# A change to a kernel

A Trainium2 kernel in raw Bass. Each change is traced through the code before it is run; then its result is given, and at the end why.

## The inputs

The reference program's inputs, by name, type and shape:

~~~text
dense_ctx: float32 [1024, 16]
ids: int32 [1024, 32]
tbl_0: float32 [1250, 64]
tbl_1: float32 [125000, 64]
tbl_2: float32 [1250, 64]
tbl_3: float32 [12500, 64]
tbl_4: float32 [12500, 64]
tbl_5: float32 [12500, 64]
tbl_6: float32 [1000, 64]
tbl_7: float32 [1250, 64]
tbl_8: float32 [125000, 64]
tbl_9: float32 [125000, 64]
tbl_10: float32 [1250, 64]
tbl_11: float32 [1000, 64]
tbl_12: float32 [1250, 64]
tbl_13: float32 [12500, 64]
tbl_14: float32 [1000, 64]
tbl_15: float32 [1250, 64]
tbl_16: float32 [1250, 64]
tbl_17: float32 [1000, 64]
tbl_18: float32 [12500, 64]
tbl_19: float32 [1000, 64]
tbl_20: float32 [1000, 64]
tbl_21: float32 [12500, 64]
tbl_22: float32 [1250, 64]
tbl_23: float32 [12500, 64]
tbl_24: float32 [1000, 64]
tbl_25: float32 [1250, 64]
tbl_26: float32 [1250, 64]
tbl_27: float32 [1000, 64]
tbl_28: float32 [1250, 64]
tbl_29: float32 [1250, 64]
tbl_30: float32 [1250, 64]
tbl_31: float32 [1250, 64]
W_top1: float32 [208, 512]
b_top1: float32 [512]
W_top2: float32 [512, 256]
b_top2: float32 [256]
W_top3: float32 [256, 1]
L0_rec_W0: float32 [128, 1024]
L0_rec_b0: float32 [128]
L0_rec_W1: float32 [128, 2048]
L0_rec_b1: float32 [128]
~~~

## The kernel

This version passes the check below. Lines that stand in the diff are not repeated here, as marked.

~~~python
from contextlib import ExitStack
import concourse.bass as bass
from concourse import mybir
F32 = mybir.dt.float32
F32R = mybir.dt.float32r
I32 = mybir.dt.int32
ALU = mybir.AluOpType
ACT = mybir.ActivationFunctionType
AX = mybir.AxisListType
P = 128
B = 1024
F = 32
D = 64
O = 128
H = O // 2
DENSE = 16
H1, H2 = 512, 256
BC = B // P
DPC = 4
C = DPC * P
# ... lines 21 to 33 stand in the diff
        def sb(name, shape, dt=F32):
            return ctx.enter_context(nc.sbuf_tensor(name, shape, dt))
        def ps(name, shape):
            return ctx.enter_context(nc.psum_tensor(name, shape, F32))
        def sem(name):
# ... lines 39 to 85 stand in the diff
        p_x = ps("p_x", [P, C])
        ids_loaded = sem("ids_loaded")
        w_loaded = sem("w_loaded")
        top_loaded = sem("top_loaded")
        gathered = [sem(f"gathered{i}") for i in range(BC)]
        emb_ready = sem("emb_ready")
        pool_made = sem("pool_made")
        ident_ready = sem("ident_ready")
        consts_ready = sem("consts_ready")
        w0_added = sem("w0_added")
        w0_folded = sem("w0_folded")
        w_turned = sem("w_turned")
# ... lines 98 to 103 stand in the diff
        quad_ready = sem("quad_ready")
        x4_ready = sem("x4_ready")
        selected = sem("selected")
        z_ready = sem("z_ready")
        contracted = sem("contracted")
        out0_ready = sem("out0_ready")
        hid_ready = sem("hid_ready")
        direct_ready = sem("direct_ready")
        direct_used = sem("direct_used")
        rel1_ready = sem("rel1_ready")
        rel1_used = sem("rel1_used")
        dense_turned = sem("dense_turned")
        feat_cleared = sem("feat_cleared")
        feat_ready = sem("feat_ready")
        top_mm = sem("top_mm")
        top_act = sem("top_act")
        stored = sem("stored")
        block = ctx.enter_context(nc.Block())
# ... lines 122 to 157 stand in the diff
        def _(sp):
            sp.dma_start(ids_sb[:, :, :], ids.rearrange("(c p) f -> p c f", p=P)).then_inc(ids_loaded, 16)
            sp.dma_start(w0_sb, w0).then_inc(w_loaded, 16)
            sp.dma_start(w1_sb, w1).then_inc(w_loaded, 16)
            sp.dma_start(b0_sb[:, :], b0.rearrange("(p a) -> p a", a=1)).then_inc(w_loaded, 16)
            sp.dma_start(b1_sb[:, :], b1.rearrange("(p a) -> p a", a=1)).then_inc(w_loaded, 16)
# ... lines 164 to 177 stand in the diff
            sp.wait_ge(stored, 16)
        @block.gpsimd
        def _(pool):
            def gather(c):
                for f in range(F):
                    pool.indirect_dma_start(
                        emb[:, c * F + f, :], None, tables[f],
                        bass.IndirectOffsetOnAxis(ap=ids_sb[:, c, f:f + 1], axis=0),
                    ).then_inc(gathered[c], 16)
            made = [0]
            def after(ins):
                made[0] += 1
                ins.then_inc(pool_made, 1)
                pool.wait_ge(pool_made, made[0])
            pool.wait_ge(ids_loaded, 16)
            gather(0)
            after(pool.memset(ident[:, :], 0.0))
            pool.affine_select(out=ident[:, :], in_=ident[:, :], compare_op=ALU.not_equal, fill=1.0, base=0,
                               pattern=[[-1, P]], channel_multiplier=1).then_inc(ident_ready, 1)
            after(pool.memset(fold[:, :], 0.0))
            for base in range(F, -P, -F):
                after(pool.affine_select(out=fold[:, :], in_=fold[:, :], compare_op=ALU.not_equal, fill=1.0,
                                         base=base, pattern=[[-1, 2 * F]], channel_multiplier=1))
            pool.tensor_copy(fold[:, 0:1], fold[:, 0:1]).then_inc(ident_ready, 1)
            for c in range(BC):
                if c + 1 < BC:
# ... lines 204 to 228 stand in the diff
            def copy_x4(t):
                act.wait_ge(quad_ready, t + 1)
# ... lines 231 to 269 stand in the diff
            relu_out1(T - 1, (T - 1) % 2)
            done = 0
            act.wait_ge(top_loaded, 16 * (TOP_LOADS - 1))
            for half in range(2):
                cols = slice(half * C, (half + 1) * C)
                for k in range(H1 // P):
                    done += 1
                    act.wait_ge(top_mm, done)
                    nc.scalar.activation(h1_sb[:, k, cols], top_bank(done - 1), ACT.Relu,
                                         bias=bt1_sb[:, k:k + 1]).then_inc(top_act, 1)
            for half in range(2):
                cols = slice(half * C, (half + 1) * C)
                for k in range(H2 // P):
                    done += 1
                    act.wait_ge(top_mm, done)
                    nc.scalar.activation(h2_sb[:, k, cols], top_bank(done - 1), ACT.Relu,
                                         bias=bt2_sb[:, k:k + 1]).then_inc(top_act, 1)
            for half in range(2):
                done += 1
                act.wait_ge(top_mm, done)
                nc.scalar.copy(y_sb[:, half * C:(half + 1) * C],
                               top_bank(done - 1)[0:1, :]).then_inc(top_act, 1)
# ... lines 292 to 298 stand in the diff
            for s in range(SHIFTS):
                nc.vector.tensor_copy(rot_r[:, s, :], fold[:, s + 1:s + 1 + F])
            nc.vector.tensor_copy(rep_r[:, :, :],
                                  fold[:, 0:F].unsqueeze(1).to_broadcast([P, 4, F])).then_inc(consts_ready, 1)
            dve.wait_ge(w_loaded, 16 * W_LOADS)
            v = w0_sb.rearrange("p (i j) -> p i j", j=F)
            nc.vector.tensor_tensor(w0_sym.rearrange("p (i j) -> p i j", j=F), v,
                                    w0_sb.rearrange("p (i j) -> p j i", j=F), ALU.add).then_inc(w0_added, 1)
# ... lines 307 to 386 stand in the diff
                                    acc0[H:P, :, :].rearrange("p c (d b) -> p c b d", b=P),
                                    AX.X, ALU.add).then_inc(feat_ready, 1)
            for half in range(2):
                dve.wait_ge(dense_turned, half + 1)
                nc.vector.tensor_copy(feat_a[0:DENSE, half * C:(half + 1) * C],
                                      p_out0[0:DENSE, :] if half == 0 else p_x[0:DENSE, :]).then_inc(feat_ready, 1)
            nc.vector.tensor_reduce(feat_b[:, :].rearrange("p (c b) -> p c b", b=P),
                                    acc1[:, :, :].rearrange("p c (d b) -> p c b d", b=P),
                                    AX.X, ALU.add).then_inc(feat_ready, 1)
        @block.tensor
# ... lines 397 to 406 stand in the diff
                        src = w0_pair[:, 4 * a:4 * a + 4, :].rearrange("p s i -> p (s i)")
                    else:
                        j = 4 * (n - 2) + a
# ... lines 410 to 421 stand in the diff
                last.then_inc(transposed, 1)
            def quadruple(t, p):
# ... lines 424 to 496 stand in the diff
                if c % 4 == 3:
                    last.then_inc(dense_turned, 1)
            pe.wait_ge(feat_ready, 4)
            done = 0
            for half in range(2):
                cols = slice(half * C, (half + 1) * C)
                for k in range(H1 // P):
                    if done >= 4:
                        pe.wait_ge(top_act, done - 3)
                    nc.tensor.matmul(top_bank(done), wt1a[:, k * P:(k + 1) * P], feat_a[:, cols], start=True, stop=False)
                    nc.tensor.matmul(top_bank(done), wt1b[:, k * P:(k + 1) * P], feat_b[:, cols], start=False,
                                     stop=True).then_inc(top_mm, 1)
                    done += 1
            for half in range(2):
                cols = slice(half * C, (half + 1) * C)
                for k in range(H2 // P):
                    pe.wait_ge(top_act, max(done - 3, 4 * (half + 1)))
                    for q in range(H1 // P):
                        last = nc.tensor.matmul(top_bank(done), wt2_sb[:, q, k * P:(k + 1) * P], h1_sb[:, q, cols],
                                                start=(q == 0), stop=(q == H1 // P - 1))
                    last.then_inc(top_mm, 1)
                    done += 1
            for half in range(2):
                cols = slice(half * C, (half + 1) * C)
                pe.wait_ge(top_act, max(done - 3, 8 + 2 * (half + 1)))
                for q in range(H2 // P):
                    last = nc.tensor.matmul(top_bank(done)[0:1, :], wt3_sb[:, q:q + 1], h2_sb[:, q, cols],
                                            start=(q == 0), stop=(q == H2 // P - 1))
                last.then_inc(top_mm, 1)
                done += 1
_FIRST = ["dense_ctx", "ids"]
_TABLES = [f"tbl_{i}" for i in range(F)]
_REST = ["L0_rec_W0", "L0_rec_b0", "L0_rec_W1", "L0_rec_b1", "W_top1", "b_top1", "W_top2", "b_top2", "W_top3"]
def kernel(**inputs):
    import numpy as np
    import concourse.bacc as bacc
    from concourse.bass_utils import run_bass_kernel_spmd
    nc = bacc.Bacc("TRN2", target_bir_lowering=False, num_devices=1)
    arrays, aps = {}, {}
    for name in _FIRST + _TABLES + _REST:
        a = np.ascontiguousarray(inputs[name])
        arrays[f"in_{name}"] = a
        aps[name] = nc.dram_tensor(f"in_{name}", a.shape, mybir.dt.from_np(a.dtype), kind="ExternalInput").ap()
    out = nc.dram_tensor("out_y", (B, 1), F32, kind="ExternalOutput").ap()
    cin_tower(nc, aps["dense_ctx"], aps["ids"], [aps[n] for n in _TABLES], *[aps[n] for n in _REST], out)
    return run_bass_kernel_spmd(nc, [arrays], core_ids=[0]).results[0]["out_y"]
~~~

## The check

Each version is built for the chip and then run in the instruction-level simulator with its race detector on. The run must end, and the outputs must be finite and agree with the reference within bounds. A version can fail by a data race, a semaphore race, a deadlock, NaN or inf, wrong values, a read of memory that it has not written, or a refusal by the build. The simulator fills memory that was never written with NaN and refuses most reads of bytes that still belong to an earlier tile.

## Change 1, to the kernel above

~~~diff
--- before.py
+++ after.py
@@ -21,13 +21,30 @@
 GPB = D // DPC
 T = BC * GPB
 SHIFTS = F // 2
-SLOTS = [("L1", 0), ("L1", 1), ("L1", 2), ("L0", 0), ("L1", 3),
-         ("L0", 1), ("L1", 4), ("L1", 5), ("L1", 6), ("L1", 7)]
+SLOTS = [("L1", 0), ("L1", 1), ("L0", 0), ("L1", 2), ("L0", 1),
+         ("L1", 3), ("L1", 4), ("L1", 5), ("L1", 6), ("L1", 7)]
 NS = len(SLOTS)
-LAG = 3
+LAG = 5
+LOW_LAG = 2
 NZ = 5
-S_OUT1 = (SLOTS.index(("L1", 7)) + LAG) - NS
-S_OUT0 = SLOTS.index(("L0", 1)) + LAG
+PLAIN = 16
+LATE = 5
+WHO_FIRST = "NVNVVNVNVN"
+WHO = "GVGGVGVGVG"
+def slots_of(t):
+    if isinstance(t, int) and t < 0:
+        return [s for s in range(NS) if SLOTS[s][0] == "L0"]
+    if isinstance(t, int) and t == T - 1:
+        return [s for s in range(NS) if SLOTS[s][0] == "L1"]
+    return list(range(NS))
+def who(t, s, first):
+    return (WHO_FIRST if (t < PLAIN if isinstance(t, int) else first) else WHO)[s]
+def count(which, t, s, first):
+    if isinstance(t, int):
+        return sum(who(u, v, None) in which for u in range(-1, t + 1) for v in slots_of(u) if u < t or v <= s)
+    t0 = 0 if first else PLAIN
+    each = sum(w in which for w in (WHO_FIRST if first else WHO))
+    return t * each + (count(which, t0, s, None) - t0 * each)
 def cin_tower(nc, dense, ids, tables, w0, b0, w1, b1, wt1, bt1, wt2, bt2, wt3, out):
     ctx = ExitStack()
     with ctx:
@@ -39,47 +56,56 @@
             return ctx.enter_context(nc.semaphore(name))
         emb = sb("emb", [P, BC * F, D])
         ids_sb = sb("ids_sb", [P, BC, F], I32)
-        stage_hi = sb("stage_hi", [P, DPC, F], F32R)
-        stage_lo = sb("stage_lo", [P, DPC, F], F32R)
         stage = sb("stage", [P, DPC, 2, 2, F], F32R)
         xhl = sb("xhl", [P, 2, C], F32R)
         x4 = sb("x4", [P, C])
-        zsq = sb("zsq", [P, C])
+        sq = sb("sq", [P, C])
+        sq_r = sb("sq_r", [P, C], F32R)
         z = sb("z", [P, NZ, 2, C])
+        z_hi = sb("z_hi", [P, NZ, 2, C], F32R)
+        z_lo = sb("z_lo", [P, NZ, 2, C], F32R)
         hid2 = sb("hid2", [P, 2, C])
         direct = sb("direct", [P, C])
         rel1 = sb("rel1", [P, 2, C])
-        acc0 = sb("acc0", [P, BC, C])
-        acc1 = sb("acc1", [P, BC, C])
+        acc0 = sb("acc0", [P, BC, C // 2])
+        acc1 = sb("acc1", [P, BC, C // 2])
         ident = sb("ident", [P, P])
         ident_r = sb("ident_r", [P, P], F32R)
-        fold = sb("fold", [P, 2 * F])
         sel_r = sb("sel_r", [P, F, H], F32R)
         rot_r = sb("rot_r", [P, SHIFTS, F], F32R)
         rep_r = sb("rep_r", [P, 4, F], F32R)
         w0_t = sb("w0_t", [P, SHIFTS // 4, O])
-        w0_sq_t = sb("w0_sq_t", [P, O])
+        w0_hi = sb("w0_hi", [P, SHIFTS // 4, O], F32R)
+        w0_lo = sb("w0_lo", [P, SHIFTS // 4, O], F32R)
+        w1_hi = sb("w1_hi", [P, F // 2, O], F32R)
+        w1_lo = sb("w1_lo", [P, F // 2, O], F32R)
+        w0_sq = sb("w0_sq", [P, O])
+        w0_sq_r = sb("w0_sq_r", [P, O], F32R)
         w1_t = sb("w1_t", [P, F // 2, O])
         b0_sb = sb("b0_sb", [P, 1])
         b1_sb = sb("b1_sb", [P, 1])
-        wt2_sb = sb("wt2_sb", [P, H1 // P, H2])
         wt3_sb = sb("wt3_sb", [P, H2 // P])
         bt1_sb = sb("bt1_sb", [P, H1 // P])
         bt2_sb = sb("bt2_sb", [P, H2 // P])
         wt1a = sb("wt1a", [P, H1])
-        wt1b = sb("wt1b", [P, H1])
         scr = z[:, :, :, :].rearrange("p a b c -> p (a b c)")
         w0_sb, w0_sym = scr[:, 0:F * F], scr[:, F * F:2 * F * F]
         w0_pair = scr[:, 2 * F * F:2 * F * F + SHIFTS * F].rearrange("p (s i) -> p s i", i=F)
         w0_diag = scr[:, 3 * F * F:3 * F * F + P].rearrange("p (r i) -> p r i", i=F)
-        w1_sb = acc1[:, 0:4, :].rearrange("p a b -> p (a b)")
-        w1_mh = acc1[:, 4:8, :].rearrange("p a b -> p (a b)")
+        fold = scr[:, 4 * F * F:4 * F * F + 2 * F]
+        w1_sb = acc1[:, :, :].rearrange("p a b -> p (a b)")
+        w1_mh = acc0[:, :, :].rearrange("p a b -> p (a b)")
         top = emb[:, :, :].rearrange("p a d -> p (a d)")
         feat_a, feat_b = top[:, 0:B], top[:, B:2 * B]
         h1_sb = top[:, 2 * B:2 * B + 4 * B].rearrange("p (k b) -> p k b", b=B)
         h2_sb = top[:, 6 * B:8 * B].rearrange("p (k b) -> p k b", b=B)
         y_sb = top[0:1, 8 * B:9 * B]
-        dense_sb = sb("dense_sb", [P, BC, DENSE])
+        off = LATE * F * D
+        wt1b = top[:, off:off + H1]
+        off += H1
+        wt2_sb = top[:, off:off + H1 // P * H2].rearrange("p (k n) -> p k n", n=H2)
+        off += H1 // P * H2
+        dense_sb = top[:, off:off + BC * DENSE].rearrange("p (c f) -> p c f", f=DENSE)
         pair = [ps(f"pair{i}", [P, 2, C]) for i in range(2)]
         p_out1 = ps("p_out1", [P, 2, C])
         p_out0 = ps("p_out0", [P, C])
@@ -98,6 +124,11 @@
         w_copied = sem("w_copied")
         acc_cleared = sem("acc_cleared")
         hi_staged = sem("hi_staged")
+        w_split = sem("w_split")
+        sq_ready = sem("sq_ready")
+        zh_ready = sem("zh_ready")
+        zl_vector = sem("zl_vector")
+        zl_pool = sem("zl_pool")
         staged = sem("staged")
         transposed = sem("transposed")
         xhl_ready = sem("xhl_ready")
@@ -122,36 +153,42 @@
         def steps(eng, step):
             step(0)
             step(1)
-            with eng.Fori(1, T // 2 - 1, 1) as i:
-                step(2 * i, 0)
-                step(2 * i + 1, 1)
+            with eng.Fori(1, PLAIN // 2, 1) as i:
+                step(2 * i, 0, True)
+                step(2 * i + 1, 1, True)
+            step(PLAIN)
+            step(PLAIN + 1)
+            with eng.Fori(PLAIN // 2 + 1, T // 2 - 1, 1) as i:
+                step(2 * i, 0, False)
+                step(2 * i + 1, 1, False)
             step(T - 2)
             step(T - 1)
-        def is_last(t):
-            return isinstance(t, int) and t == T - 1
         def has(t, k):
             return not isinstance(t, int) or 0 <= t + k < T
-        TURNS = 1 + SHIFTS // 4 + F // 2
-        BATCHES = [(0, 1), (1, 4), (5, 4), (9, 4), (13, 4), (17, 4)]
+        BATCHES = [1, 4, 4, 4, 4, 4]
         TOP_ACTS = 2 * (H1 // P) + 2 * (H2 // P) + 2
         def turned(n):
             return pair[n % 2][:, 0, :]
         TOP_BANKS = [pair[0][:, 0, :], pair[0][:, 1, :], pair[1][:, 0, :], pair[1][:, 1, :]]
         def top_bank(n):
             return TOP_BANKS[n % 4]
-        ZBASE = 2
-        def slot_number(t, s):
-            if isinstance(t, int) and t == T - 1:
-                return ZBASE + t * NS + [i for i, x in enumerate(SLOTS) if x[0] == "L1"].index(s)
-            return ZBASE + t * NS + s
-        def slot_buffer(t, p, s):
+        def pos(t, s):
             if isinstance(t, int):
-                return slot_number(t, s) % NZ
-            return (ZBASE + s + p * NS) % NZ
-        def slot_bank(t, s):
-            if isinstance(t, int):
-                return slot_number(t, s) % 2
-            return (ZBASE + s) % 2
+                return count("NVG", t, s, None) - 1
+            return t * NS + (pos(0, s))
+        def at(t, p, s, n):
+            return pos(t, s) % n if isinstance(t, int) else (p * NS + pos(0, s)) % n
+        def lagged(t, p, first, n, lag):
+            slots = slots_of(t)
+            if n >= lag:
+                return t, p, first, slots[n - lag]
+            if not has(t, -1):
+                before = [(-1, 1, None, s) for s in slots_of(-1)]
+                k = len(before) - lag + n
+                return before[k] if k >= 0 else None
+            return t - 1, 1 - p, first, NS - lag + n
+        def rest(t, p, lag):
+            return [(t, p, None, s) for s in slots_of(t)[-lag:]]
         W_LOADS = 4
         TOP_LOADS = 9
         @block.sync
@@ -164,14 +201,15 @@
             sp.wait_ge(feat_cleared, 1)
             sp.dma_start(wt1a[0:DENSE, :], wt1[O + H:O + H + DENSE, :]).then_inc(top_loaded, 16)
             sp.dma_start(wt1a[H:P, :], wt1[0:H, :]).then_inc(top_loaded, 16)
-            sp.dma_start(wt1b[:, :], wt1[H:H + O, :]).then_inc(top_loaded, 16)
-            sp.dma_start(wt2_sb[:, :, :], wt2.rearrange("(k p) n -> p k n", p=P)).then_inc(top_loaded, 16)
             sp.dma_start(wt3_sb[:, :], wt3.rearrange("(k p) n -> p (k n)", p=P),
                          allow_slow_non_contiguous=True).then_inc(top_loaded, 16)
             sp.dma_start(bt1_sb[:, :], bt1.rearrange("(k p) -> p k", p=P),
                          allow_slow_non_contiguous=True).then_inc(top_loaded, 16)
             sp.dma_start(bt2_sb[:, :], bt2.rearrange("(k p) -> p k", p=P),
                          allow_slow_non_contiguous=True).then_inc(top_loaded, 16)
+            sp.wait_ge(staged, (LATE + 1) * GPB)
+            sp.dma_start(wt1b[:, :], wt1[H:H + O, :]).then_inc(top_loaded, 16)
+            sp.dma_start(wt2_sb[:, :, :], wt2.rearrange("(k p) n -> p k n", p=P)).then_inc(top_loaded, 16)
             sp.dma_start(dense_sb[:, :, :], dense.rearrange("(c p) f -> p c f", p=P)).then_inc(top_loaded, 16)
             sp.wait_ge(top_act, TOP_ACTS)
             sp.dma_start(out.rearrange("b a -> a b"), y_sb).then_inc(stored, 16)
@@ -204,25 +242,46 @@
                     gather(c + 1)
                 pool.wait_ge(gathered[c], 16 * F)
                 pool.sem_inc(emb_ready, 1)
+            def low_part(t, p, first, s):
+                if who(t, s, first) != "G":
+                    return
+                pool.wait_ge(zh_ready, count("VG", t, s, first))
+                buf = at(t, p, s, NZ)
+                pool.tensor_tensor(z_lo[:, buf, :, :], z[:, buf, :, :], z_hi[:, buf, :, :],
+                                   ALU.subtract).then_inc(zl_pool, 1)
+            def step(t, p=None, first=None):
+                p = t % 2 if p is None else p
+                for s in slots_of(t):
+                    low_part(t, p, first, s)
+            step(PLAIN)
+            step(PLAIN + 1)
+            with pool.Fori(PLAIN // 2 + 1, T // 2 - 1, 1) as i:
+                step(2 * i, 0, False)
+                step(2 * i + 1, 1, False)
+            step(T - 2)
+            step(T - 1)
         @block.scalar
         def _(act):
             act.wait_ge(w_loaded, 16 * W_LOADS)
-            for n, (first, count) in enumerate(BATCHES):
+            for n in range(len(BATCHES)):
                 act.wait_ge(w_turned, n + 1)
-                src = turned(n)[:, 0:count * O]
+                width = BATCHES[n] * O
                 if n == 0:
-                    dst = w0_sq_t[:, :]
+                    full, high = w0_sq[:, :], w0_sq_r[:, :]
                 elif n == 1:
-                    dst = w0_t[:, :, :].rearrange("p a b -> p (a b)")
+                    full, high = (w[:, :, :].rearrange("p a b -> p (a b)") for w in (w0_t, w0_hi))
                 else:
-                    dst = w1_t[:, 4 * (n - 2):4 * (n - 1), :].rearrange("p a b -> p (a b)")
-                nc.scalar.copy(dst, src).then_inc(w_copied, 1)
+                    full, high = (w[:, 4 * (n - 2):4 * (n - 1), :].rearrange("p a b -> p (a b)")
+                                  for w in (w1_t, w1_hi))
+                nc.scalar.copy(full, turned(n)[:, 0:width]).then_inc(w_copied, 1)
+                nc.scalar.copy(high, turned(n)[:, 0:width]).then_inc(w_copied, 1)
             def stage_high(t):
                 act.wait_ge(emb_ready, t // GPB + 1)
                 if not isinstance(t, int) or t > 0:
-                    act.wait_ge(staged, 2 * t)
-                src = emb[:, bass.ds((t // GPB) * F, F), bass.ds((t % GPB) * DPC, DPC)]
-                nc.scalar.copy(stage_hi[:, :, :].rearrange("p d f -> p f d"), src).then_inc(hi_staged, 1)
+                    act.wait_ge(transposed, t)
+                src = emb[:, bass.ds((t // GPB) * F, F), bass.ds((t % GPB) * DPC, DPC)].rearrange("p f d -> p d f")
+                nc.scalar.copy(stage[:, :, :, 0, :],
+                               src.unsqueeze(2).to_broadcast([P, DPC, 2, F])).then_inc(hi_staged, 1)
             def copy_xhl(t, p):
                 act.wait_ge(transposed, t + 1)
                 nc.scalar.copy(xhl[:, p, :], p_x[:, :]).then_inc(xhl_ready, 1)
@@ -231,39 +290,54 @@
                 if not isinstance(t, int) or t > 0:
                     act.wait_ge(out0_ready, t)
                 nc.scalar.copy(x4[:, :], p_x[:, :]).then_inc(x4_ready, 1)
-                nc.scalar.activation(zsq[:, :], p_x[:, :], ACT.Square).then_inc(x4_ready, 1)
+                nc.scalar.activation(sq[:, :], p_x[:, :], ACT.Square).then_inc(x4_ready, 1)
+                act.wait_ge(x4_ready, 2 * (t + 1))
+                nc.scalar.copy(sq_r[:, :], sq[:, :]).then_inc(x4_ready, 1)
             def relu_out0(t, p):
                 act.wait_ge(out0_ready, t + 1)
                 if not isinstance(t, int) or t > 1:
-                    act.wait_ge(z_ready, ZBASE + (t - 1) * NS)
+                    act.wait_ge(z_ready, pos(t - 2, NS - 1) + 1)
                 nc.scalar.activation(hid2[0:H, p, :], p_out0[0:H, :], ACT.Relu,
                                      bias=b0_sb[0:H, :]).then_inc(hid_ready, 1)
                 nc.scalar.activation(hid2[H:P, p, :], p_out0[0:H, :], ACT.Relu,
                                      bias=b0_sb[0:H, :]).then_inc(hid_ready, 1)
                 if not isinstance(t, int) or t > 0:
-                    act.wait_ge(direct_used, t)
+                    act.wait_ge(direct_used, 2 * t)
                 nc.scalar.activation(direct[H:P, :], p_out0[H:P, :], ACT.Relu,
                                      bias=b0_sb[H:P, :]).then_inc(direct_ready, 1)
             def relu_out1(t, p):
-                act.wait_ge(contracted, slot_number(t, NS - 1) + 1)
+                act.wait_ge(contracted, pos(t, NS - 1) + 1)
                 if not isinstance(t, int) or t > 1:
-                    act.wait_ge(rel1_used, t - 1)
+                    act.wait_ge(rel1_used, 2 * (t - 1))
                 nc.scalar.activation(rel1[:, p, :], p_out1[:, p, :], ACT.Relu,
                                      bias=b1_sb[:, :]).then_inc(rel1_ready, 1)
+            def high_part(t, p, first, s):
+                if who(t, s, first) == "N":
+                    return
+                act.wait_ge(z_ready, pos(t, s) + 1)
+                if not isinstance(t, int) or pos(t, s) >= NZ:
+                    act.wait_ge(contracted, pos(t, s) + 1 - NZ)
+                buf = at(t, p, s, NZ)
+                nc.scalar.copy(z_hi[:, buf, :, :], z[:, buf, :, :]).then_inc(zh_ready, 1)
             stage_high(0)
             copy_xhl(0, 0)
             copy_x4(0)
+            for s in slots_of(-1):
+                high_part(-1, 1, None, s)
             stage_high(1)
             relu_out0(0, 0)
-            def step(t, p=None):
+            def step(t, p=None, first=None):
                 p = t % 2 if p is None else p
                 if has(t, 1):
                     copy_xhl(t + 1, 1 - p)
-                    copy_x4(t + 1)
-                if has(t, -1):
-                    relu_out1(t - 1, 1 - p)
-                if has(t, 2):
-                    stage_high(t + 2)
+                for n, s in enumerate(slots_of(t)):
+                    high_part(t, p, first, s)
+                    if n == 0 and has(t, 1):
+                        copy_x4(t + 1)
+                    if n == LAG - 1 and has(t, -1):
+                        relu_out1(t - 1, 1 - p)
+                    if n == 6 and has(t, 2):
+                        stage_high(t + 2)
                 if has(t, 1):
                     relu_out0(t + 1, 1 - p)
             steps(act, step)
@@ -292,7 +366,6 @@
         @block.vector
         def _(dve):
             nc.vector.memset(wt1a[:, :], 0.0).then_inc(feat_cleared, 1)
-            nc.vector.memset(acc0[:, :, :], 0.0).then_inc(acc_cleared, 1)
             dve.wait_ge(ident_ready, 2)
             nc.vector.tensor_copy(ident_r[:, :], ident[:, :])
             nc.vector.tensor_copy(sel_r[:, :, :], fold[:, 0:F].unsqueeze(2).to_broadcast([P, F, H]))
@@ -307,80 +380,105 @@
             nc.vector.tensor_copy(w1_mh.rearrange("p (m h) -> p m h", h=H),
                                   w1_sb.rearrange("p (h m) -> p m h", m=F))
             for r in range(4):
-                nc.vector.tensor_scalar(w0_diag[:, r, :], w0_sb[:, 0:F * F:F + 1], 0.25, None, ALU.mult)
+                nc.vector.tensor_scalar(w0_diag[:, r, :], w0_sb[:, 0:F * F:F + 1], 1.0, None, ALU.mult)
             dve.wait_ge(w0_added, 1)
             for s in range(1, SHIFTS + 1):
                 scale = 0.5 if s == SHIFTS else 1.0
                 split = F - s
                 nc.vector.tensor_scalar(w0_pair[:, s - 1, 0:split], w0_sym[:, s:s + (F + 1) * (split - 1) + 1:F + 1],
                                         scale, None, ALU.mult)
-                at = (F + 1) * split + s - F
+                start = (F + 1) * split + s - F
                 last = nc.vector.tensor_scalar(w0_pair[:, s - 1, split:F],
-                                               w0_sym[:, at:at + (F + 1) * (s - 1) + 1:F + 1],
+                                               w0_sym[:, start:start + (F + 1) * (s - 1) + 1:F + 1],
                                                scale, None, ALU.mult)
             last.then_inc(w0_folded, 1)
+            for n in range(len(BATCHES)):
+                dve.wait_ge(w_copied, 2 * (n + 1))
+                if n == 0:
+                    for q in (1, 3):
+                        rows = slice(q * F, (q + 1) * F)
+                        last = nc.vector.tensor_tensor(w0_sq_r[rows, :], w0_sq[rows, :], w0_sq_r[rows, :],
+                                                       ALU.subtract)
+                elif n == 1:
+                    last = nc.vector.tensor_tensor(w0_lo[:, :, :], w0_t[:, :, :], w0_hi[:, :, :], ALU.subtract)
+                else:
+                    k = slice(4 * (n - 2), 4 * (n - 1))
+                    last = nc.vector.tensor_tensor(w1_lo[:, k, :], w1_t[:, k, :], w1_hi[:, k, :], ALU.subtract)
+                last.then_inc(w_split, 1)
             def stage_low(t):
                 dve.wait_ge(hi_staged, t + 1)
-                if not isinstance(t, int) or t > 0:
-                    dve.wait_ge(transposed, t)
-                src = emb[:, bass.ds((t // GPB) * F, F), bass.ds((t % GPB) * DPC, DPC)]
-                for hl in range(2):
-                    for copy in range(2):
-                        dst = stage[:, :, copy, hl, :].rearrange("p d f -> p f d")
-                        hi = stage_hi[:, :, :].rearrange("p d f -> p f d")
-                        if hl == 0:
-                            last = nc.vector.tensor_copy(dst, hi)
-                        else:
-                            last = nc.vector.tensor_tensor(dst, src, hi, ALU.subtract)
-                last.then_inc(staged, 2)
-            def multiply(g, buf, bank, other):
+                src = emb[:, bass.ds((t // GPB) * F, F), bass.ds((t % GPB) * DPC, DPC)].rearrange("p f d -> p d f")
+                nc.vector.tensor_tensor(stage[:, :, :, 1, :], src.unsqueeze(2).to_broadcast([P, DPC, 2, F]),
+                                        stage[:, :, :, 0, :], ALU.subtract).then_inc(staged, 1)
+            def squares_low(t):
+                dve.wait_ge(x4_ready, 3 * (t + 1))
+                nc.vector.tensor_tensor(sq_r[H:P, :], sq[H:P, :], sq_r[H:P, :], ALU.subtract).then_inc(sq_ready, 1)
+            def multiply(t, p, first, s, other):
+                g = pos(t, s)
                 dve.wait_ge(selected, g + 1)
-                if not isinstance(g, int) or g >= NZ:
+                if not isinstance(t, int) or g >= NZ:
                     dve.wait_ge(contracted, g + 1 - NZ)
-                nc.vector.tensor_tensor(z[:, buf, :, :], pair[bank][:, :, :],
+                nc.vector.tensor_tensor(z[:, at(t, p, s, NZ), :, :], pair[at(t, p, s, 2)][:, :, :],
                                         other.unsqueeze(1).to_broadcast([P, 2, C]),
                                         ALU.mult).then_inc(z_ready, 1)
+            def low_part(entry):
+                if entry is None or who(entry[0], entry[3], entry[2]) != "V":
+                    return
+                t, p, first, s = entry
+                dve.wait_ge(zh_ready, count("VG", t, s, first))
+                buf = at(t, p, s, NZ)
+                nc.vector.tensor_tensor(z_lo[:, buf, :, :], z[:, buf, :, :], z_hi[:, buf, :, :],
+                                        ALU.subtract).then_inc(zl_vector, 1)
+            def add_up(t, acc, src, used):
+                for half in range(2):
+                    if half or not isinstance(t, int) or t > 0:
+                        dve.wait_ge(used, 2 * t + half)
+                    dst = acc[:, bass.ds(t // GPB, 1), :]
+                    nc.vector.tensor_tensor(dst, dst, src[:, half * (C // 2):(half + 1) * (C // 2)].unsqueeze(1),
+                                            ALU.add).then_inc(used, 1)
             def add_direct(t):
                 dve.wait_ge(direct_ready, t + 1)
-                if not isinstance(t, int) or t > 0:
-                    dve.wait_ge(direct_used, t)
-                dst = acc0[H:P, bass.ds(t // GPB, 1), :]
-                nc.vector.tensor_tensor(dst, dst, direct[H:P, :].unsqueeze(1), ALU.add).then_inc(direct_used, 1)
+                add_up(t, acc0[H:P, :, :], direct[H:P, :], direct_used)
             def add_rel1(t, p):
                 dve.wait_ge(rel1_ready, t + 1)
-                if not isinstance(t, int) or t > 0:
-                    dve.wait_ge(rel1_used, t)
-                dst = acc1[:, bass.ds(t // GPB, 1), :]
-                nc.vector.tensor_tensor(dst, dst, rel1[:, p, :].unsqueeze(1), ALU.add).then_inc(rel1_used, 1)
+                add_up(t, acc1[:, :, :], rel1[:, p, :], rel1_used)
             stage_low(0)
-            dve.wait_ge(x4_ready, 2)
-            for q in range(2):
-                multiply(q, q, q, x4[:, :])
+            squares_low(0)
+            for s in slots_of(-1):
+                multiply(-1, 1, None, s, x4[:, :])
+            for s in slots_of(-1):
+                low_part((-1, 1, None, s))
             stage_low(1)
             dve.wait_ge(w_turned, len(BATCHES))
+            nc.vector.memset(acc0[:, :, :], 0.0).then_inc(acc_cleared, 1)
             nc.vector.memset(acc1[:, :, :], 0.0).then_inc(acc_cleared, 1)
             dve.wait_ge(acc_cleared, 2)
-            def step(t, p=None):
+            def step(t, p=None, first=None):
                 p = t % 2 if p is None else p
-                for s, (kind, k) in enumerate(SLOTS):
-                    if kind == "L0" and not has(t, 1):
-                        continue
-                    g = slot_number(t, s)
+                for n, s in enumerate(slots_of(t)):
+                    kind, k = SLOTS[s]
                     if s == 0:
                         dve.wait_ge(hid_ready, 2 * (t + 1))
                     if (kind, k) == ("L0", 0):
-                        dve.wait_ge(x4_ready, 2 * (t + 2))
-                    multiply(g, slot_buffer(t, p, s), slot_bank(t, s), x4[:, :] if kind == "L0" else hid2[:, p, :])
+                        dve.wait_ge(x4_ready, 3 * (t + 2))
+                    multiply(t, p, first, s, x4[:, :] if kind == "L0" else hid2[:, p, :])
+                    entry = lagged(t, p, first, n, LOW_LAG)
+                    if entry is not None and (not isinstance(entry[0], int) or entry[0] >= 0):
+                        low_part(entry)
                     if s == 1:
                         add_direct(t)
-                    if s == 4 and has(t, 2):
+                    if s == 5 and has(t, 1):
+                        squares_low(t + 1)
+                    if s == 7 and has(t, 2):
                         stage_low(t + 2)
-                    if s == 6 and has(t, -1):
+                    if s == LAG + 1 and has(t, -1):
                         add_rel1(t - 1, 1 - p)
             steps(dve, step)
+            for entry in rest(T - 1, (T - 1) % 2, LOW_LAG):
+                low_part(entry)
             add_rel1(T - 1, (T - 1) % 2)
-            dve.wait_ge(rel1_used, T)
-            dve.wait_ge(direct_used, T)
+            dve.wait_ge(rel1_used, 2 * T)
+            dve.wait_ge(direct_used, 2 * T)
             nc.vector.memset(feat_a[:, :], 0.0).then_inc(feat_cleared, 1)
             dve.wait_ge(feat_cleared, 2)
             nc.vector.tensor_reduce(feat_a[H:P, :].rearrange("p (c b) -> p c b", b=P),
@@ -397,10 +495,10 @@
         def _(pe):
             pe.wait_ge(ident_ready, 1)
             pe.wait_ge(w0_folded, 1)
-            for n, (first, count) in enumerate(BATCHES):
+            for n, batch in enumerate(BATCHES):
                 if n >= 2:
-                    pe.wait_ge(w_copied, n - 1)
-                for a in range(count):
+                    pe.wait_ge(w_copied, 2 * (n - 1))
+                for a in range(batch):
                     if n == 0:
                         src = w0_diag.rearrange("p r i -> p (r i)")
                     elif n == 1:
@@ -410,12 +508,13 @@
                         src = w1_mh[:, j * P:(j + 1) * P]
                     last = nc.tensor.transpose(turned(n)[:, a * O:(a + 1) * O], src, ident[:, :])
                 last.then_inc(w_turned, 1)
-            pe.wait_ge(w_copied, len(BATCHES))
+            pe.wait_ge(w_copied, 2 * len(BATCHES))
+            pe.wait_ge(w_split, len(BATCHES))
             pe.wait_ge(consts_ready, 1)
             def transpose_chunk(t):
-                pe.wait_ge(staged, 2 * (t + 1))
+                pe.wait_ge(staged, t + 1)
                 if not isinstance(t, int) or t > 0:
-                    pe.wait_ge(x4_ready, 2 * t)
+                    pe.wait_ge(x4_ready, 3 * t)
                 for d in range(DPC):
                     last = nc.tensor.matmul(p_x[:, d * P:(d + 1) * P], stage[:, d, :, :, :].rearrange("p c l f -> p (c l f)"), ident_r[:, :],
                                             start=True, stop=True)
@@ -424,73 +523,84 @@
                 pe.wait_ge(xhl_ready, t + 1)
                 nc.tensor.matmul(p_x[:, :], rep_r[0:2 * F, :, :].rearrange("p r i -> p (r i)"), xhl[0:2 * F, p, :],
                                  start=True, stop=True).then_inc(quad_ready, 1)
-            def select(g, bank, kind, k, p):
-                if not isinstance(g, int) or g >= 2:
+            def select(t, p, first, s):
+                kind, k = SLOTS[s]
+                g = pos(t, s)
+                px = p if kind == "L1" else 1 - p
+                if not isinstance(t, int) or g >= 2:
                     pe.wait_ge(z_ready, g - 1)
                 for a in range(2):
                     rows = slice(a * 2 * F, (a + 1) * 2 * F)
                     j = 2 * k + a
                     pick = (sel_r[rows, 2 * j:2 * j + 2, :] if kind == "L1" else rot_r[rows, 4 * j:4 * j + 4, :]
                             ).rearrange("p a b -> p (a b)")
-                    last = nc.tensor.matmul(pair[bank][:, a, :], pick, xhl[rows, p, :], start=True, stop=True)
+                    last = nc.tensor.matmul(pair[at(t, p, s, 2)][:, a, :], pick, xhl[rows, px, :],
+                                            start=True, stop=True)
                 last.then_inc(selected, 1)
             def squares(t):
-                pe.wait_ge(x4_ready, 2 * (t + 1))
-                nc.tensor.matmul(p_out0[:, :], w0_sq_t[:, :], zsq[:, :], start=False,
+                pe.wait_ge(sq_ready, t + 1)
+                nc.tensor.matmul(p_out0[:, :], w0_sq_r[:, :], sq_r[:, :], start=False,
                                  stop=True).then_inc(out0_ready, 1)
+            def contract(entry):
+                if entry is None:
+                    return
+                t, p, first, s = entry
+                kind, k = SLOTS[s]
+                if (kind, k) == ("L0", 0) and (not isinstance(t, int) or t >= 0):
+                    pe.wait_ge(direct_ready, t + 1)
+                if (kind, k) == ("L1", 0) and (not isinstance(t, int) or t > 1):
+                    pe.wait_ge(rel1_ready, t - 1)
+                maker = who(t, s, first)
+                if maker == "N":
+                    pe.wait_ge(z_ready, pos(t, s) + 1)
+                else:
+                    pe.wait_ge(zh_ready, count("VG", t, s, first))
+                buf = at(t, p, s, NZ)
+                full, high, low = (w1_t, w1_hi, w1_lo) if kind == "L1" else (w0_t, w0_hi, w0_lo)
+                dst = p_out1[:, p, :] if kind == "L1" else p_out0[:, :]
+                tiles = F // 2 if kind == "L1" else SHIFTS // 4
+                work = []
+                for a in range(2):
+                    j = 2 * k + a
+                    if maker == "N":
+                        work.append((full[:, j, :], z[:, buf, a, :], False))
+                    else:
+                        work += [(high[:, j, :], z_hi[:, buf, a, :], False), (low[:, j, :], z_hi[:, buf, a, :], False)]
+                if maker != "N":
+                    work += [(high[:, 2 * k + a, :], z_lo[:, buf, a, :], a == 0) for a in range(2)]
+                for i, (w, x, needs_low) in enumerate(work):
+                    if needs_low and maker == "V":
+                        pe.wait_ge(zl_vector, count("V", t, s, first))
+                    if needs_low and maker == "G":
+                        pe.wait_ge(zl_pool, count("G", t, s, first))
+                    last = nc.tensor.matmul(dst, w, x, start=(k == 0 and i == 0),
+                                            stop=(kind == "L1" and 2 * k + 2 == tiles and i == len(work) - 1))
+                last.then_inc(contracted, 1)
+                if (kind, k) == ("L0", 1):
+                    squares(t + 1)
             transpose_chunk(0)
             quadruple(0, 0)
-            for q in range(2):
-                select(q, q, "L0", q, 0)
-            def finish(entry, t):
-                dt, s, p, g, buf = entry
-                kind, k = SLOTS[s]
-                tt = t + dt
-                if (kind, k) == ("L0", 0) and (not isinstance(tt, int) or tt >= 0):
-                    pe.wait_ge(direct_ready, tt + 1)
-                if (kind, k) == ("L1", 0) and (not isinstance(tt, int) or tt > 1):
-                    pe.wait_ge(rel1_ready, tt - 1)
-                pe.wait_ge(z_ready, g + 1)
-                for a in range(2):
-                    j = 2 * k + a
-                    if kind == "L1":
-                        last = nc.tensor.matmul(p_out1[:, p, :], w1_t[:, j, :], z[:, buf, a, :],
-                                                start=(j == 0), stop=(j == F // 2 - 1))
-                    else:
-                        last = nc.tensor.matmul(p_out0[:, :], w0_t[:, j, :], z[:, buf, a, :],
-                                                start=(j == 0), stop=False)
-                last.then_inc(contracted, 1)
-                if (kind, k) == ("L0", 1):
-                    squares(tt + 1)
-            def step(t, p=None):
+            for s in slots_of(-1):
+                select(-1, 1, None, s)
+            for s in slots_of(-1):
+                contract((-1, 1, None, s))
+            def step(t, p=None, first=None):
                 p = t % 2 if p is None else p
-                last_step = not has(t, 1)
-                if not last_step:
+                if has(t, 1):
                     transpose_chunk(t + 1)
-                slots = [s for s in range(NS) if not (last_step and SLOTS[s][0] == "L0")]
-                for n, s in enumerate(slots):
-                    if s == 2 and not last_step:
+                for n, s in enumerate(slots_of(t)):
+                    if n == 1 and has(t, 1):
                         quadruple(t + 1, 1 - p)
-                    kind, k = SLOTS[s]
-                    g = slot_number(t, s)
-                    select(g, slot_bank(t, s), kind, k, p if kind == "L1" else 1 - p)
-                    if n >= LAG:
-                        b = slots[n - LAG]
-                        finish((0, b, p, slot_number(t, b), slot_buffer(t, p, b)), t)
-                    elif has(t, -1):
-                        b = NS - LAG + n
-                        gb = g - LAG
-                        bufb = gb % NZ if isinstance(t, int) else (ZBASE + s + p * NS - LAG) % NZ
-                        finish((-1, b, 1 - p, gb, bufb), t)
-                if last_step:
-                    for b in slots[-LAG:]:
-                        finish((0, b, p, slot_number(t, b), slot_buffer(t, p, b)), t)
-            for q in range(2):
-                finish((-1, SLOTS.index(("L0", q)), 1, q, q), 0)
+                    select(t, p, first, s)
+                    entry = lagged(t, p, first, n, LAG)
+                    if entry is not None and (not isinstance(entry[0], int) or entry[0] >= 0):
+                        contract(entry)
             steps(pe, step)
+            for entry in rest(T - 1, (T - 1) % 2, LAG):
+                contract(entry)
             pe.wait_ge(top_loaded, 16 * (TOP_LOADS - 1))
             pe.wait_ge(direct_ready, T)
-            pe.wait_ge(x4_ready, 2 * T)
+            pe.wait_ge(x4_ready, 3 * T)
             for c in range(BC):
                 bank = p_out0 if c < 4 else p_x
                 last = nc.tensor.transpose(bank[0:DENSE, (c % 4) * P:(c % 4 + 1) * P], dense_sb[:, c, :], ident[:, :])
~~~

### Trace

1. Hunks in order.
 - Constants: `SLOTS` reordered, `LAG = 5`, `LOW_LAG`, `PLAIN`, `WHO` strings, `slots_of`, `who`, `count`.
 - Buffers: `stage_hi` and `zsq` go; `sq`, `sq_r`, `z_hi`, `z_lo` and the hi/lo weights come. `acc0`/`acc1` are halved, `fold` moves into `scr`, `w1_mh` into `acc0`, and `wt1b`, `wt2_sb`, `dense_sb` into `emb`.
 - Semaphores: `w_split`, `sq_ready`, `zh_ready`, `zl_vector`, `zl_pool` are new.
 - Index helpers: `pos`, `at`, `lagged`, `rest`; `steps` has two loops.
 - Sync: three late loads behind `staged`.
 - Pool: `low_part` steps.
 - Scalar: weight splits, direct writes of `stage`, three increments of `x4_ready` per chunk, `high_part`.
 - Vector: `acc0` memset moved, weight splits, `squares_low`, `low_part`, `add_up` in halves.
 - Tensor: `contract` with split products, new thresholds.

2. Numbering. `pos(-1,2)=0` and `pos(-1,4)=1`; `pos(0,s)=2+s`; a middle `pos(t,s)=10t+2+s`. The last step starts at 1272 and has 8 L1 slots, ending at 1279. `at` uses p*10 modulo 5 or 2, which is 0, so the symbolic and integer forms agree. Symbolic `count` is anchored at t0=0 or 16; the loops run 2..15 and 18..125, with 16, 17, 126, 127 unrolled. `lagged` at t=16 gives integer 15, at t=18 gives 17. The counts hold.

3. Is there a slot deadlock? At slot g the tensor queue issues `select(g)` after `z_ready >= g-1`, then contracts g-5. `multiply(g)` wants `contracted >= g-4`, which that contract supplies. A V contract needs the high part of g-5 and the low part of g-5; the vector queue issues the latter after `multiply(g-3)`; a G contract takes its low part from the pool queue, and an N contract needs only `z`. All are earlier. No cycle.

4. Reuse of `z`, `z_hi`, `z_lo`. `high_part` waits for `contracted >= pos+1-NZ` before overwriting `z_hi`. A V contract waits for `zl_vector`, a G contract for `zl_pool`, so the readers of `z` and `z_hi` are finished before `contracted` rises. The pool's `z_lo` write sits behind `zh_ready`, hence behind the contract five positions earlier. Ordered.

5. Overlays. `off` starts at 5*32*64 = 10240 floats, and the three buffers end at 11904, inside chunk 5 (10240 to 12288). `staged >= 96` means `stage_low` of t=95 is done, and its `hi_staged` wait covers the scalar reads. `y_sb` ends at 9216, so nothing meets. Eight loads match `16 * (TOP_LOADS - 1)` = 128. `fold` lies at floats 4096 to 4160, in z buffer 4, past `w0_diag`, which ends at 3200; position 4 is the first to write it, well after the constants. The `acc0` memset comes after `w_turned >= 6`, so the transposes have read `w1_mh`.

6. Space in bytes per partition. emb 65536, ids 1024, stage 2048, xhl 4096, x4/sq/sq_r 6144, three z buffers 61440, hid2 4096, direct 2048, rel1 4096, accumulators 16384, idents 1024, sel_r 8192, rot_r 2048, rep_r 512, w0 trio 6144, w1 trio 24576, w0_sq pair 1024, wt1a 2048, small ones 40. The total is 212520. The Trainium skill's SBUF page leaves about 208 KiB, about 212,800 bytes. It fits by about 300 bytes, still positive if the five small buffers are padded to 32 bytes.

7. Weights and accumulators. `w_copied` rises by 2 per batch; the vector waits 2(n+1), the tensor queue 2(n-1) for bank reuse. `add_up` waits `2*t+half` on its own semaphore, and `relu_out0` waits `direct_used >= 2t`. `relu_out1` waits 2(t-1). These thresholds were all doubled consistently. The diagonal scale 1.0 is right: the four row groups carry hi·hi, lo·hi, hi·lo and lo·lo.

8. `x4_ready` now has three increments per chunk. Readers: `transpose_chunk` waits `3 * t`, `squares_low` `3 * (t + 1)`, the L0 multiply `3 * (t + 2)`, the tail `3 * T`. One more wait is in `copy_x4`:
 `nc.scalar.activation(sq[:, :], p_x[:, :], ACT.Square).then_inc(x4_ready, 1)`
 `act.wait_ge(x4_ready, 2 * (t + 1))`
 `nc.scalar.copy(sq_r[:, :], sq[:, :]).then_inc(x4_ready, 1)`
 Does this wait cover the Square? Before chunk t the count is 3t; the x4 copy makes it 3t+1, the Square 3t+2.
 - t=0: the wait is for 2, which is exactly the Square. Covered.
 - t=1: the wait is for 4. Chunk 0 left 3 and the x4 copy makes 4, so the wait passes with the Square still unfinished; 5 would be needed.
 - t=2: the wait is for 6, already reached when chunk 1 ended.
 - t=127: the wait is for 256, long passed at 381.

9. Could something else order `sq` before its read? The instructions between are only that wait. `out0_ready` and `quad_ready` come before the Square and concern the previous readers and `p_x`. Both instructions are on the scalar queue, but strict FIFO issue is not data visibility: the Trainium skill's VectorE page reports stale same-engine reads with no semaphore, one of them a ScalarE accumulator output used as the next op's scale, and says AWS's compiler treats a same-engine read-after-write as needing a semaphore. The kernel waits on its own engine elsewhere for this reason (`after` on pool, `w0_added` on vector). From t=1 the write and read of `sq` [P, 512] have no edge between them.

10. Remaining places. `stage_high` waits `transposed >= t`, so the single `stage` is free. The old contents of `sq` are protected by `out0_ready >= t`, since `squares` waits `sq_ready`. `p_out0` is guarded by `direct_ready`, `p_out1` by `rel1_ready`. The mixed plain and F32R products each pair operands of one dtype. Nothing further breaks.

11. Weighing: the only fault met is the threshold `2 * (t + 1)` on a semaphore that advances by three per chunk. It lies in the program's ordering and is present on every schedule from chunk 1. The race detector should report the read of `sq` by the `sq_r` copy against the Square before values are compared. Stale squares could be the consequence on a chip. The forecast is a data race.

Verdict before the run: it fails with a data race (chance of passing: 4 in 100).

### Result

The version failed with a data race.

~~~text
RaceCondition: Single-core race (core 0)
READ(sq) without proper synchronization with prior op WRITE(sq) which is Activation instruction #25, but this READ is only synchronized with Activation instructions through #24.
Prior Instruction I-1038 : ACT Activation out=[dt.float32@sq_set:[[512, 128], [1, 512]]] in=[dt.float32@p_x_set:[[512, 128], [1, 512]], 0, 1, 0] func=ActivationFunctionType.Square  update:S[x4_ready]++1
Current Instruction I-1040 : ACT TensorCopy wait:S[x4_ready]>=4 out=[dt.float32r@sq_r_set:[[512, 128], [1, 512]]] in=[dt.float32@sq_set:[[512, 128], [1, 512]]]  update:S[x4_ready]++1
~~~

## Trying a fix

Step 8 found it: the message's READ is the `sq_r` copy I-1040, its prior WRITE the Square I-1038, Activation instruction #25. The wait printed, `S[x4_ready]>=4`, is `2 * (t + 1)` at t=1, which the `x4` copy already satisfies; the Square brings 5, so the threshold must be `3 * t + 2`.

~~~diff
--- before.py
+++ after.py
@@ -292,5 +292,5 @@
                 nc.scalar.copy(x4[:, :], p_x[:, :]).then_inc(x4_ready, 1)
                 nc.scalar.activation(sq[:, :], p_x[:, :], ACT.Square).then_inc(x4_ready, 1)
-                act.wait_ge(x4_ready, 2 * (t + 1))
+                act.wait_ge(x4_ready, 3 * t + 2)
                 nc.scalar.copy(sq_r[:, :], sq[:, :]).then_inc(x4_ready, 1)
             def relu_out0(t, p):
~~~

At chunk t the count stands at 3t, the `x4` copy makes 3t+1 and the Square 3t+2, so the new wait covers the Square for every t and cannot block, since both increments precede it on the scalar queue. No buffer or other threshold changes. The remaining risk is a second fault behind the first: the run stopped at chunk 1, before the pool's low parts, the late loads and the values were tried. Chance of passing: 77 in 100.

The patched version passed the check.

The pass confirms the new threshold in every chunk and shows no second fault behind the first. The patch cures the fault: the wait now needs the Square's own increment and no later one. The rest of the change stays, and only the early start of the `sq_r` copy, which was never sound, is given up. No other printed place needs mending. The patched version was not run on a chip.

## Why change 1 failed

The deciding rule comes from the message and the code: a wait orders a read after a write only if its threshold cannot be reached without the increment of that write, or of an instruction ordered after it.

Before the change the scalar queue never read the Square's output: `zsq` went to the tensor queue, whose `2 * (t + 1)` counted both increments of a chunk.

On a chip the harm is unclear, not run. The Trainium skill's VectorE page measures stale same-engine reads without a semaphore, including a ScalarE accumulator output used as the next op's `scale`. The case here, a full tile written and then copied by consecutive ScalarE instructions, was not tried on a chip.

The trace in hindsight. The forecast before the first run was right. Step 8 decided it, and step 9 rightly found no other edge between the Square and the copy.

Step 7 holds: the waits on `w_copied`, `direct_used` and `rel1_used` were doubled with their increments, and `2*t+half` in `add_up` fits its two increments per chunk. Recounted, the step 6 buffers give 212520 bytes, about 300 under about 212,800; the build got as far as the race check, which settles that doubt.

The failing run settles that FIFO issue on the scalar queue does not satisfy the checker. The pass of the patched version bears out the last sentence of step 10, that nothing further breaks under this check.

To carry over. When a change adds an increment per iteration to a shared semaphore, recompute every wait on it for the first two iterations, including waits by the same engine; a threshold right at t=0 can already be short at t=1.
